# A change to a kernel

A Trainium2 kernel in raw Bass. Each change is traced through the code before it is run; then its result is given, and at the end why.

## The inputs

From the reference program:

~~~python
kernel_name = 'mk_xattn_ffn_d2_seqx_r4_e4c340'
~~~

The reference program's inputs, by name, type and shape:

~~~text
x: float32 [2, 512, 1024]
ctx_4096: float32 [2, 1024, 1024]
L0_xattn_x1_scale: float32 [1]
L0_xattn_x1_zp: float32 [1]
L0_xattn_x2_scale: float32 [1]
L0_xattn_x2_zp: float32 [1]
L0_ffn_gate_w: float32 [8, 1024]
L0_ffn_base_w: float32 [1024, 1024]
L0_ffn_base_b: float32 [1024]
L0_ffn_lora_A: float32 [8, 16, 1024]
L0_ffn_lora_B: float32 [8, 1024, 16]
L1_ffn_lora_A: float32 [8, 16, 1024]
L1_ffn_lora_B: float32 [8, 1024, 16]
L1_ffn_W: float32 [1024, 1024]
L1_ffn_bias: float32 [1024]
L1_ffn_lora_weights: float32 [8]
~~~

## The kernel

This version passes the check below. Parts that the changes do not touch are left out, as marked.

~~~python
from concourse import mybir
from contextlib import ExitStack
F32 = mybir.dt.float32
F32R = mybir.dt.float32r
BF16 = mybir.dt.bfloat16
U32 = mybir.dt.uint32
ALU = mybir.AluOpType
ACT = mybir.ActivationFunctionType
AX = mybir.AxisListType
def two_layer_kernel(nc, x, ctx, ctx_t, q_scalars, gate_t, w0_t, b0, a0_t, bb0_t, a1, bb1_t, w1_t, b1, lora_w, out):
    P = nc.NUM_PARTITIONS
    BATCHES, ROWS, D = x.shape
    KT = D // P
    TILES = ROWS // P
    HALF = D // 2
    KH = KT // 2
    EXPERTS, RANK = 8, 16
    ER = EXPERTS * RANK
    LOW = ER + EXPERTS
    TOP = 2
    SCALING = 2.0
    EPS = 1e-5
    QMAX = 255.0
    MID = 128.0
    MAGIC = 12582912.0
    QMM, FFN0, QK, PV, FFN1 = STAGES = range(5)
    JOBS = len(STAGES) * TILES
    RAW = 3
    SEQ = []
# ... lines 30 to 35 left out
    N = len(SEQ)
    POS = {j: n for n, j in enumerate(SEQ)}
    def rank(*stages):
        of = [n for n in range(N) if SEQ[n][1] in stages]
        return {n: i for i, n in enumerate(of)}
    nth = {s: rank(s) for s in STAGES}
# ... lines 42 to 44 left out
    NEXT_NORM = {QMM: FFN0, FFN0: QK, PV: FFN1}
    PREV_SUM = {v: k for k, v in NEXT_NORM.items()}
    def norm_no(n):
        b, s, t = SEQ[n]
        return nth[QMM][n] if s == QMM else nth_normed[POS[b, PREV_SUM[s], t]]
    LOAD_X = {POS[j]: (b, t) for b in range(1, BATCHES) for t, j in enumerate(
        [(b - 1, FFN1, 1), (b - 1, FFN1, 2), (b - 1, FFN1, 3), (b, FFN0, 0)])}
    NORM_X = {POS[j]: (b, t) for b in range(1, BATCHES) for t, j in enumerate(
        [(b - 1, FFN1, 1), (b - 1, FFN1, 2), (b, QMM, 1), (b, QMM, 2)])}
    NORM_X |= {POS[0, QMM, 2]: (0, 3)}
    is_quant = lambda n: 0 <= n < N and SEQ[n][1] == QMM
    MAKE_FIRST = [n + 1 if n + 1 < N and not is_quant(n) else None for n in range(N)]
    MAKE_LAST = [n + 2 if n + 2 < N and is_quant(n + 1) else None for n in range(N)]
    TRANSPOSE_AT = [KT - 2 if n == 0 else 0 if is_quant(n) else KH for n in range(N)]
    LOAD_BIAS = {POS[j]: (b, s) for b in range(BATCHES) for s, j in ((FFN0, (b, QMM, 1)), (FFN1, (b, QK, 0)))}
    def lot(m, b, first, count):
        return [(m, b, k) for k in range(first, first + count)]
    window_units = {n: [] for n in range(N)}
    first_units = {POS[0, QMM, 0]: [0], POS[0, QMM, 1]: [1], POS[0, QMM, 2]: [2], POS[0, FFN0, 0]: [3, 4, 5, 6, 7]}
    for b in range(BATCHES):
        plan = [((b, QMM, 1), [("lora0a", b, 0), ("lora0b", b, 0)]),
                ((b, FFN0, 1), lot("kt", b, 0, 3)), ((b, FFN0, 2), lot("kt", b, 3, 3)), ((b, FFN0, 3), lot("kt", b, 6, 2)),
                ((b, QK, 0), lot("v", b, 0, 3)), ((b, QK, 1), lot("v", b, 3, 3)), ((b, QK, 2), lot("v", b, 6, 2)),
                ((b, QK, 3), [("lora1a", b, 0), ("lora1b", b, 0)] if b == 0 else []),
                ((b, PV, 0), lot("w1", b, 0, 3)), ((b, PV, 1), lot("w1", b, 3, 3)), ((b, PV, 2), lot("w1", b, 6, 2))]
        if b + 1 < BATCHES:
            plan += [((b, PV, 3), lot("q2", b + 1, 0, 2)), ((b, FFN1, 0), lot("q2", b + 1, 2, 4)),
                     ((b, FFN1, 1), lot("q2", b + 1, 6, 2) + lot("w0", b + 1, 0, 2)),
                     ((b, FFN1, 2), lot("w0", b + 1, 2, 3)), ((b, FFN1, 3), lot("w0", b + 1, 5, 3))]
        for j, lots in plan:
            window_units[POS[j]] += lots
    units = [u for n in range(N) for u in window_units[n]]
    unit_no = {u: i for i, u in enumerate(units)}
    es = ExitStack()
    with es:
        at = [(nc.sbuf_base + 31) // 32 * 32]
        size = {F32: 4, F32R: 4, BF16: 2, U32: 4}
        def place(name, shape, dt, over=None):
            if over is None:
                over = at[0]
                n = size[dt]
                for d in shape[1:]:
                    n *= d
                at[0] += (n + 31) // 32 * 32
            return nc.alloc_sbuf_tensor_at(name, shape, dt, offset=over), over
        x_sb, _ = place("x_sb", [P, TILES, D], F32)
        r0_hi, _ = place("r0_hi", [P, KT, D], F32R)
        r0_lo, _ = place("r0_lo", [P, KT, D], F32R)
        r1_hi, r1_hi_at = place("r1_hi", [P, KT, D], F32R)
        r1_lo, r1_lo_at = place("r1_lo", [P, KT, D], F32R)
        first_ctx, _ = place("first_ctx", [P, KT, D], F32, over=r1_hi_at)
        first_w0, _ = place("first_w0", [P, KT, D], F32, over=r1_lo_at)
# ... lines 97 to 100 left out
        q2, _ = place("q2", [P, KT, D], BF16, over=e_at)
# ... lines 102 to 110 left out
        col_term, _ = place("col_term", [P, D], F32)
        bias, _ = place("bias", [P, D], F32)
# ... lines 113 to 120 left out
        def cols(n=1):
            free[0] += n
            assert free[0] <= 112
            return small[:, free[0] - n:free[0]]
# ... lines 125 to 131 left out
        q_scale, q_shift, q_mean, row_term = cols(), cols(), cols(), cols(TILES)
# ... lines 133 to 135 left out
        acc = es.enter_context(nc.psum_tensor("acc", [P, 2, D], F32))
        tp = es.enter_context(nc.psum_tensor("tp", [P, 2, HALF], F32))
        low_ps = es.enter_context(nc.psum_tensor("low_ps", [P, HALF], F32))
        lowt_ps = es.enter_context(nc.psum_tensor("lowt_ps", [P, HALF], F32))
        sem = lambda name: es.enter_context(nc.semaphore(name))
# ... lines 141 to 148 left out
        bias_in = sem("bias_in")
        out_done = [sem(f"out_done{t}") for t in range(TILES)]
        consts_ready = sem("consts_ready")
        pool_step = sem("pool_step")
        input_rstd_ready = sem("input_rstd_ready")
        rstd_ready = sem("rstd_ready")
        x_added = sem("x_added")
        dve_step = sem("dve_step")
        scalars_ready = sem("scalars_ready")
        coef_ready = sem("coef_ready")
        input_var_ready = sem("input_var_ready")
        var_ready = sem("var_ready")
        rows_ready = sem("rows_ready")
        q1_ready = sem("q1_ready")
        lo_done = sem("lo_done")
        first_lo = sem("first_lo")
        unit_lo = sem("unit_lo")
        folded = sem("folded")
        gate_lo = sem("gate_lo")
        acc_free = sem("acc_free")
        col_term_ready = sem("col_term_ready")
        max_ready = sem("max_ready")
# ... lines 171 to 173 left out
        table_loaded = sem("table_loaded")
        first_hi = sem("first_hi")
        unit_hi = sem("unit_hi")
        gate_hi = sem("gate_hi")
        y1_ready = sem("y1_ready")
        row_term_ready = sem("row_term_ready")
        x_row_added = sem("x_row_added")
        hi_done = sem("hi_done")
        exp_done = sem("exp_done")
        gap_exp_ready = sem("gap_exp_ready")
        lowt_hi_done = sem("lowt_hi_done")
        tr_done = sem("tr_done")
        acc_done = sem("acc_done")
# ... lines 187 to 191 left out
        def unit_dest(m, k):
            if m in dest:
                return dest[m][0][:, k, :], dest[m][1][:, k, :]
            if m in ("lora0a", "lora1a"):
                return a_parts[:, :, 0, 0:ER], a_parts[:, :, 1, 0:ER]
            return bb_hi[:, :], bb_lo[:, :]
        def unit_raw(u):
            m, slot = units[u][0], raw[:, u % RAW, :]
            if m in ("lora0a", "lora1a"):
                return slot.rearrange("p (k e) -> p k e", k=KT)
            return slot
        w1_folded = nc.dram_tensor("w1_folded", [D, D], F32).ap()
        def folds(m, b):
            return m == "w1" and b == 0
        def stored_count(k):
            slot = [unit_no["w1", 0, i] % RAW for i in range(k + 1)]
            return 16 * slot.count(slot[k])
        def unit_source(m, b, k):
            r = slice(k * P, (k + 1) * P)
            if m == "w1" and b:
                return w1_folded[r, :]
            return {"kt": ctx_t[b, r, :], "v": ctx[b, r, :], "q2": ctx[b, r, :], "w1": w1_t[r, :], "w0": w0_t[r, :],
                    "lora0a": a0_t, "lora0b": bb0_t, "lora1a": a1, "lora1b": bb1_t}[m]
        def last_reader(m, b):
            last = TILES - 1
            if m in ("lora0a", "lora0b", "kt"):
                return POS[b - 1, FFN1, last] if b else None
            if m in ("v", "lora1a", "lora1b"):
                return POS[b, FFN0, last]
            if m == "w1":
                return POS[b, QK, last]
            return POS[b - 1, PV, last] if m == "w0" else None
        block = es.enter_context(nc.Block())
        @block.sync
        def _(sp):
            def load_x(t):
                sp.dma_start(x_sb[:, t, :], x[0, t * P:(t + 1) * P, :]).then_inc(x_in[t], 16)
            sp.dma_start(scalars, q_scalars.partition_broadcast(P)).then_inc(scalars_in, 16)
            load_x(0)
            for k in range(KT):
                sp.dma_start(first_ctx[:, k, :], ctx[0, k * P:(k + 1) * P, :]).then_inc(first_ctx_in[k], 16)
                if k == KH - 1:
                    load_x(1)
            load_x(2)
            for k in range(KH):
                sp.dma_start(first_w0[:, k, :], w0_t[k * P:(k + 1) * P, :]).then_inc(first_w0_in[k], 16)
            sp.dma_start(coef_raw, lora_w).then_inc(coef_in, 16)
            sp.dma_start(gate_raw[:, :, :], gate_t).then_inc(gate_in, 16)
            for u in range(2):
                m, b, k = units[u]
                sp.dma_start(raw[:, u % RAW, :], unit_source(m, b, k)).then_inc(raw_in[u % RAW], 16)
            load_x(3)
            for k in range(KH, KT):
                sp.dma_start(first_w0[:, k, :], w0_t[k * P:(k + 1) * P, :]).then_inc(first_w0_in[k], 16)
            for u, (m, b, k) in enumerate(units[2:], 2):
                if u >= RAW:
# ... lines 248 to 251 left out
                if m == "w1" and b and k == 0:
                    for ok in range(KT):
                        sp.wait_ge(folded_stored[unit_no["w1", 0, ok] % RAW], stored_count(ok))
                sp.dma_start(raw[:, u % RAW, :], unit_source(m, b, k)).then_inc(raw_in[u % RAW], 16)
        @block.gpsimd
        def _(pool):
            steps = [0]
            def own(ins):
                steps[0] += 1
                ins.then_inc(pool_step, 1)
                pool.wait_ge(pool_step, steps[0])
            own(nc.gpsimd.memset(ident[:, :], 0.0))
            own(nc.gpsimd.affine_select(out=ident[:, :], in_=ident[:, :], compare_op=ALU.not_equal, fill=1.0,
# ... lines 265 to 270 left out
            own(last)
            nc.gpsimd.memset(top_w, 0.0).then_inc(consts_ready, 1)
            def inverse_deviation(n):
                _, s, t = SEQ[n]
                pool.wait_ge(input_var_ready if s == QMM else var_ready, norm_no(n) + 1)
                power = nc.gpsimd.tensor_tensor(out=rstd[:, t:t + 1], in0=var_eps[:, t:t + 1], in1=minus_half, op=ALU.pow)
                if s != QMM:
                    power.then_inc(rstd_ready, 1)
                    return
                own(power)
                if nth[QMM][n]:
                    pool.wait_ge(y1_ready, nth[QMM][n])
                own(nc.gpsimd.tensor_tensor(out=q_scale, in0=rstd[:, t:t + 1], in1=inv_s1, op=ALU.mult))
                own(nc.gpsimd.tensor_tensor(out=q_mean, in0=mv[:, 2 * t:2 * t + 1], in1=q_scale, op=ALU.mult))
                nc.gpsimd.tensor_tensor(out=q_shift, in0=z1, in1=q_mean, op=ALU.subtract).then_inc(input_rstd_ready, 1)
            def add_vector(n):
                _, s, t = SEQ[n]
                if s == QMM:
                    pool.wait_ge(x_row_added, nth[QMM][n] + 1)
                    pool.wait_ge(col_term_ready, SEQ[n][0] + 1)
                else:
                    pool.wait_ge(rows_ready, nth_float[n] + 1)
                    pool.wait_ge(bias_in, 16 * (2 * SEQ[n][0] + (1 if s == FFN0 else 2)))
                nc.gpsimd.tensor_tensor(out=x_sb[:, t, :], in0=x_sb[:, t, :], in1=(col_term if s == QMM else bias)[:, :],
                                        op=ALU.add).then_inc(x_added, 1)
            pool.wait_ge(scalars_ready, 1)
            inverse_deviation(POS[0, QMM, 0])
            inverse_deviation(POS[0, QMM, 1])
            inverse_deviation(POS[0, QMM, 2])
            for n in range(N):
                if n and SEQ[n - 1][1] in NEXT_NORM:
                    b, s, t = SEQ[n - 1]
                    inverse_deviation(POS[b, NEXT_NORM[s], t])
                if n in nth_added:
                    add_vector(n)
                if n in NORM_X:
                    b, t = NORM_X[n]
                    inverse_deviation(POS[b, QMM, t])
        @block.vector
        def _(dve):
            steps = [0]
            def own(ins):
                steps[0] += 1
                ins.then_inc(dve_step, 1)
                dve.wait_ge(dve_step, steps[0])
            def norm_stats(n):
                _, s, t = SEQ[n]
                ready = input_var_ready if s == QMM else var_ready
                st = stats.rearrange("p (h c) -> p h c", h=2)
                nc.vector.bn_stats(out=st[:, 0, :], in_=x_sb[:, t, 0:HALF])
                own(nc.vector.bn_stats(out=st[:, 1, :], in_=x_sb[:, t, HALF:D]))
                own(nc.vector.bn_aggr(out=mv[:, 2 * t:2 * t + 2], in_=st))
                nc.vector.tensor_scalar(var_eps[:, t:t + 1], mv[:, 2 * t + 1:2 * t + 2], EPS, None,
                                        ALU.add).then_inc(ready, 1)
                dve.wait_ge(ready, norm_no(n) + 1)
            def round_q(dst, v):
                own(nc.vector.tensor_scalar(v, v, MAGIC, MAGIC, ALU.add, ALU.max))
                return nc.vector.tensor_scalar(dst, v, MAGIC + QMAX, MAGIC + MID, ALU.min, ALU.subtract)
            def make_rows(n):
                b, s, t = SEQ[n]
                if s == QMM:
                    if nth[QMM][n]:
                        before = [m for m in range(n) if SEQ[m][1] == QMM][-1]
                        dve.wait_ge(tr_done, 2 * before + 2)
                        dve.wait_ge(row_term_ready, nth[QMM][n])
                    dve.wait_ge(y1_ready, nth[QMM][n] + 1)
                    round_q(q1[:, :], rows[:, :]).then_inc(q1_ready, 1)
                    return
                if n:
                    if SEQ[n - 1][1] == QMM:
                        dve.wait_ge(q1_ready, nth[QMM][n - 1] + 1)
                    else:
                        dve.wait_ge(tr_done, 2 * (n - 1) + 2)
                if s == PV:
                    nc.vector.tensor_scalar(rows[:, :], e_sb[:, t, :], e_inv[:, t:t + 1], None,
                                            ALU.mult).then_inc(rows_ready, 1)
                    return
                dve.wait_ge(rstd_ready, norm_no(n) + 1)
                nc.vector.tensor_scalar(rows[:, :], x_sb[:, t, :], mv[:, 2 * t:2 * t + 1], rstd[:, t:t + 1],
                                        ALU.subtract, ALU.mult).then_inc(rows_ready, 1)
            def split_low_half(n):
                for h in range(2):
                    ks = slice(h * KH, (h + 1) * KH)
                    dve.wait_ge(hi_done, 2 * n + h + 1)
                    nc.vector.tensor_tensor(out=rt_lo[:, n % 2, ks, :],
                                            in0=tp[:, h, :].rearrange("p (k r) -> p k r", k=KH),
                                            in1=rt_hi[:, n % 2, ks, :].bitcast(F32),
                                            op=ALU.subtract).then_inc(lo_done, 1)
            def fold_unit(u):
                m, b, k = units[u]
                dve.wait_ge(raw_in[u % RAW], 16 * (u // RAW + 1))
                dve.wait_ge(fold_done, k + 1)
                for h, ps in enumerate((low_ps, lowt_ps)):
                    part = raw[:, u % RAW, h * HALF:(h + 1) * HALF]
                    both = nc.vector.tensor_tensor(out=part, in0=ps[:, :], in1=part, op=ALU.add)
                both.then_inc(folded, 1)
            def do_unit(u):
# ... lines 368 to 370 left out
                if m == "q2":
                    dve.wait_ge(rows_ready, nth_float[POS[b - 1, PV, k // 2]] + 1)
                    round_q(q2[:, k, :], src).then_inc(unit_lo, 1)
                    return
                hi, lo = unit_dest(m, k)
# ... lines 376 to 378 left out
                if m == "lora1b":
                    dve.wait_ge(coef_ready, 1)
                    nc.vector.scalar_tensor_tensor(out=lo, in0=src, scalar=coef, in1=hi.bitcast(F32),
                                                   op0=ALU.mult, op1=ALU.subtract).then_inc(unit_lo, 1)
                else:
                    nc.vector.tensor_tensor(out=lo, in0=src, in1=hi.bitcast(F32), op=ALU.subtract).then_inc(unit_lo, 1)
                if m == "lora0a":
                    dve.wait_ge(gate_hi, b + 1)
                    nc.vector.tensor_tensor(out=a_parts[:, :, 1, ER:], in0=gate_raw[:, :, :],
                                            in1=a_parts[:, :, 0, ER:].bitcast(F32), op=ALU.subtract).then_inc(gate_lo, 1)
            def do_first_unit(k):
                dve.wait_ge(first_hi, KT + k + 1)
                nc.vector.tensor_tensor(out=r0_lo[:, k, :], in0=first_w0[:, k, :], in1=r0_hi[:, k, :].bitcast(F32),
                                        op=ALU.subtract).then_inc(first_lo, 1)
            def column_term(b):
                if b:
                    dve.wait_ge(x_added, nth_added[POS[b - 1, QMM, TILES - 1]] + 1)
                dve.wait_ge(colsum_done, b + 1)
                nc.vector.tensor_scalar(col_term[:, 0:HALF], low_ps[:, :], col_add, col_f, ALU.add, ALU.mult)
                nc.vector.tensor_scalar(col_term[:, HALF:D], lowt_ps[:, :], col_add, col_f, ALU.add,
                                        ALU.mult).then_inc(col_term_ready, 1)
            def take_sums(n):
                b, s, t = SEQ[n]
                dve.wait_ge(acc_done, n + 1)
                a, xt = acc[:, n % 2, :], x_sb[:, t, :]
                if s == QK:
                    own(nc.vector.tensor_reduce(out=neg_max[:, 0:1], in_=a, axis=AX.X, op=ALU.max))
                    if nth[QK][n]:
                        dve.wait_ge(exp_done, nth[QK][n])
                    nc.vector.tensor_scalar(neg_max[:, 1:2], neg_max[:, 0:1], -1.0, None,
                                            ALU.mult).then_inc(max_ready, 1)
                    return
                if s != PV:
                    dve.wait_ge(x_added, nth_added[n] + 1)
                if s == QMM:
                    added = nc.vector.scalar_tensor_tensor(out=xt, in0=a, scalar=s12, in1=xt, op0=ALU.mult, op1=ALU.add)
                else:
                    added = nc.vector.tensor_tensor(out=xt, in0=a, in1=xt, op=ALU.add)
                added.then_inc(acc_free, 1)
                dve.wait_ge(acc_free, n + 1)
                if s != FFN1:
                    norm_stats(POS[b, NEXT_NORM[s], t])
            def invert_sum(n):
                t = SEQ[n][2]
                dve.wait_ge(exp_done, nth[QK][n] + 1)
                nc.vector.reciprocal(e_inv[:, t:t + 1], e_sum[:, t:t + 1]).then_inc(acc_free, 1)
                dve.wait_ge(acc_free, n + 1)
            def low_rank(n):
                s = SEQ[n][1]
                dve.wait_ge(low_done, nth[FFN0][n] + 1)
                if nth[FFN0][n]:
                    dve.wait_ge(lowt_done, nth[FFN0][n])
                own(nc.vector.tensor_copy(low[:, :], low_ps[:, LOW:2 * LOW]))
                own(nc.vector.tensor_tensor(out=low[:, :], in0=low_ps[:, 0:LOW], in1=low[:, :], op=ALU.add))
                logits = low[:, ER:]
                own(nc.vector.max(out=top, in_=logits))
                nc.vector.max_index(out=idx[:, :], in_max=top, in_values=logits)
                nc.vector.tensor_tensor(out=gap, in0=top[:, 1:2], in1=top[:, 0:1], op=ALU.subtract).then_inc(gap_ready, 1)
                dve.wait_ge(gap_ready, nth[FFN0][n] + 1)
                own(nc.vector.tensor_copy(idx_f, idx[:, 0:TOP]))
                dve.wait_ge(gap_exp_ready, nth[FFN0][n] + 1)
                own(nc.vector.tensor_scalar(gap_den, gap_exp, 1.0, None, ALU.add))
                own(nc.vector.reciprocal(top_w[:, 0:1], gap_den))
# ... lines 442 to 452 left out
            def split_low_rank(n):
                dve.wait_ge(lowt_hi_done, nth[FFN0][n] + 1)
                nc.vector.tensor_tensor(out=lowt_lo[:, :], in0=lowt_ps[:, 0:P], in1=lowt_hi[:, :].bitcast(F32),
                                        op=ALU.subtract).then_inc(lowt_lo_done, 1)
            dve.wait_ge(scalars_in, 16)
            nc.vector.reciprocal(inv_s1, s1)
# ... lines 459 to 463 left out
            nc.vector.tensor_tensor(out=col_f, in0=s12, in1=col_f, op=ALU.mult)
            nc.vector.tensor_scalar(col_add, d2, float(D), None, ALU.mult).then_inc(scalars_ready, 1)
            dve.wait_ge(scalars_ready, 1)
            dve.wait_ge(x_in[0], 16)
            norm_stats(POS[0, QMM, 0])
            for k in range(KT):
                if k == 2:
                    make_rows(0)
                if k == 4:
                    dve.wait_ge(x_in[1], 16)
                    norm_stats(POS[0, QMM, 1])
                if k == KT - 1:
                    make_rows(1)
                dve.wait_ge(first_hi, k + 1)
                round_q(q2[:, k, :], first_ctx[:, k, :]).then_inc(first_lo, 1)
            dve.wait_ge(x_in[2], 16)
            norm_stats(POS[0, QMM, 2])
            dve.wait_ge(consts_ready, 1)
            for n in range(N):
                b, s, t = SEQ[n]
                nxt = n + 1
                todo = [(do_first_unit, k) for k in first_units.get(n, [])]
                for m, ub, k in window_units[n]:
                    if folds(m, ub):
                        todo.append((fold_unit, unit_no[m, ub, k]))
                    todo.append((do_unit, unit_no[m, ub, k]))
                def some(keep):
                    while len(todo) > keep:
                        do, u = todo.pop(0)
                        do(u)
                if SEQ[n - 1] == (0, QMM, 0):
                    column_term(0)
                if n:
                    take_sums(n - 1)
                if b and (s, t) == (QMM, 0):
                    column_term(b)
                if MAKE_FIRST[n]:
                    make_rows(MAKE_FIRST[n])
                if s == FFN0:
                    some(max(len(todo) - 1, 0))
                    low_rank(n)
                if n and SEQ[n - 1][1] == QK:
                    invert_sum(n - 1)
                if s == PV:
                    some(max(len(todo) - 1, 0) if len(todo) < 3 else len(todo) - 1)
                elif s != QMM:
                    some(0 if n in first_units or len(todo) == 1 else len(todo) // 2)
                if nxt < N and SEQ[nxt][1] != QMM:
                    split_low_half(nxt)
                if s == FFN0:
                    split_low_rank(n)
                if MAKE_LAST[n] and is_quant(n):
                    make_rows(MAKE_LAST[n])
                some(0)
                if MAKE_LAST[n] and not is_quant(n):
                    make_rows(MAKE_LAST[n])
                if n in NORM_X:
                    nb, nt = NORM_X[n]
                    dve.wait_ge(x_in[nt], 16 * (nb + 1))
                    norm_stats(POS[nb, QMM, nt])
            take_sums(N - 1)
        @block.scalar
        def _(act):
            def scale_rows(n):
                t = SEQ[n][2]
                act.wait_ge(input_rstd_ready, nth[QMM][n] + 1)
                if n:
                    if SEQ[n - 1][1] == QMM:
                        act.wait_ge(q1_ready, nth[QMM][n - 1] + 1)
                    else:
                        act.wait_ge(tr_done, 2 * (n - 1) + 2)
                nc.scalar.activation(rows[:, :], x_sb[:, t, :], ACT.Identity, bias=q_shift,
                                     scale=q_scale).then_inc(y1_ready, 1)
            def add_row_term(n):
                t = SEQ[n][2]
                act.wait_ge(tr_done, 2 * n + 2)
                nc.scalar.activation(q1[:, :], q1[:, :], ACT.Copy, scale=row_f,
                                     accum_out=row_term[:, t:t + 1]).then_inc(row_term_ready, 1)
                act.wait_ge(row_term_ready, nth[QMM][n] + 1)
                nc.scalar.activation(x_sb[:, t, :], x_sb[:, t, :], ACT.Identity,
                                     bias=row_term[:, t:t + 1]).then_inc(x_row_added, 1)
            def split_high_half(n):
                s = SEQ[n][1]
                for h in range(2):
                    ks = slice(h * KH, (h + 1) * KH)
                    act.wait_ge(tr_done, 2 * n + h + 1)
                    if s == QMM:
                        src = tp[:, h, 0:HALF // 2].bitcast(BF16).rearrange("p (k r) -> p k r", k=KH)
                        dst = q1_t[n % 2][:, ks, :]
                    else:
                        src = tp[:, h, :].rearrange("p (k r) -> p k r", k=KH)
                        dst = rt_hi[:, n % 2, ks, :]
                    nc.scalar.activation(dst, src, ACT.Copy).then_inc(hi_done, 1)
            def do_unit(u):
                m, b, k = units[u]
                src = unit_raw(u)
                act.wait_ge(raw_in[u % RAW], 16 * (u // RAW + 1))
                if folds(m, b):
                    act.wait_ge(folded, k + 1)
                    act.dma_start(w1_folded[k * P:(k + 1) * P, :], src).then_inc(folded_stored[u % RAW], 16)
                reader = last_reader(m, b)
                if reader is not None:
                    act.wait_ge(acc_done, reader + 1)
                if m == "kt" and b == 0:
                    act.wait_ge(first_lo, 2 * KT)
                if m == "q2":
                    nc.scalar.activation(src, src, ACT.Identity, bias=z2, scale=inv_s2).then_inc(unit_hi, 1)
                    return
                hi, _ = unit_dest(m, k)
                if m == "lora1b":
                    act.wait_ge(coef_ready, 1)
                scale = coef if m == "lora1b" else 1.0
                nc.scalar.activation(hi, src, ACT.Copy, scale=scale).then_inc(unit_hi, 1)
                if m == "lora0a":
                    act.wait_ge(gate_in, 16)
                    nc.scalar.activation(a_parts[:, :, 0, ER:], gate_raw[:, :, :], ACT.Copy).then_inc(gate_hi, 1)
            def do_first_unit(k):
                act.wait_ge(first_w0_in[k], 16)
                nc.scalar.activation(r0_hi[:, k, :], first_w0[:, k, :], ACT.Copy).then_inc(first_hi, 1)
            def exponentials(n):
                t = SEQ[n][2]
                act.wait_ge(max_ready, nth[QK][n] + 1)
                nc.scalar.activation(e_sb[:, t, :], acc[:, n % 2, :], ACT.Exp, bias=neg_max[:, 1:2],
                                     accum_out=e_sum[:, t:t + 1]).then_inc(exp_done, 1)
            def load_bias(b, s):
                if (b, s) != (0, FFN0):
                    last = (b - 1, FFN1, TILES - 1) if s == FFN0 else (b, FFN0, TILES - 1)
                    act.wait_ge(x_added, nth_added[POS[last]] + 1)
                act.dma_start(bias[:, :], (b0 if s == FFN0 else b1).partition_broadcast(P)).then_inc(bias_in, 16)
            def store(n):
                b, _, t = SEQ[n]
                act.wait_ge(acc_free, n + 1)
                act.dma_start(out[b, t * P:(t + 1) * P, :], x_sb[:, t, :]).then_inc(out_done[t], 16)
            act.wait_ge(consts_ready, 1)
            nc.scalar.activation(gap_exp, minus_half, ACT.Exp).then_inc(table_loaded, 1)
            act.wait_ge(scalars_ready, 1)
            for k in range(KT):
                if k == 1:
                    scale_rows(0)
                if k == 5:
                    split_high_half(0)
                    add_row_term(0)
                if k == 6:
                    scale_rows(1)
                act.wait_ge(first_ctx_in[k], 16)
                nc.scalar.activation(first_ctx[:, k, :], first_ctx[:, k, :], ACT.Identity, bias=z2,
                                     scale=inv_s2).then_inc(first_hi, 1)
            for n in range(N):
                b, s, t = SEQ[n]
                nxt = n + 1
                todo = [(do_unit, unit_no[u]) for u in window_units[n]] + [(do_first_unit, k) for k in first_units.get(n, [])]
                def some(keep):
                    while len(todo) > keep:
                        do, u = todo.pop(0)
                        do(u)
# ... lines 619 to 624 left out
                if s == FFN0:
                    some(max(len(todo) - 1, 0))
                    act.wait_ge(gap_ready, nth[FFN0][n] + 1)
                    nc.scalar.activation(gap_exp, gap, ACT.Exp).then_inc(gap_exp_ready, 1)
                if s == PV:
                    some(max(len(todo) - 1, 0) if folds("w1", b) else len(todo) // 2)
                elif s != QMM:
                    some(0 if n in first_units or len(todo) == 1 else len(todo) // 2)
                if nxt < N:
                    split_high_half(nxt)
                    if is_quant(nxt):
                        add_row_term(nxt)
                if n in LOAD_BIAS:
                    load_bias(*LOAD_BIAS[n])
                if n in LOAD_X:
                    lb, lt = LOAD_X[n]
                    act.wait_ge(out_done[lt], 16 * lb)
                    act.dma_start(x_sb[:, lt, :], x[lb, lt * P:(lt + 1) * P, :]).then_inc(x_in[lt], 16)
                if s == FFN0:
                    act.wait_ge(lowt_done, nth[FFN0][n] + 1)
                    nc.scalar.activation(lowt_hi[:, :], lowt_ps[:, 0:P], ACT.Copy).then_inc(lowt_hi_done, 1)
                if MAKE_LAST[n] and is_quant(MAKE_LAST[n]):
# ... lines 647 to 649 left out
            for t in range(TILES):
                act.wait_ge(out_done[t], 16 * BATCHES)
        @block.tensor
        def _(pe):
            def transposes(n):
                s = SEQ[n][1]
                if s == QMM:
                    pe.wait_ge(q1_ready, nth[QMM][n] + 1)
                else:
                    pe.wait_ge(rows_ready, nth_float[n] + 1)
                for h in range(2):
                    for i in range(KH):
                        k = h * KH + i
                        if s == QMM:
                            dst = tp[:, h, 0:HALF // 2].bitcast(BF16)[:, i * P:(i + 1) * P]
                            last = nc.tensor.transpose(dst, q1[:, k * P:(k + 1) * P], ident16[:, :])
                        else:
                            last = nc.tensor.transpose(tp[:, h, i * P:(i + 1) * P],
                                                       rows[:, k * P:(k + 1) * P], ident[:, :])
                    last.then_inc(tr_done, 1)
            def matrix_ready(s, b, k):
                if s == FFN0 and b == 0:
                    pe.wait_ge(first_lo, KT + k + 1)
                elif s == QMM and b == 0:
                    pe.wait_ge(first_lo, k + 1)
                else:
                    m = {QMM: "q2", FFN0: "w0", QK: "kt", PV: "v", FFN1: "w1"}[s]
                    pe.wait_ge(unit_lo, unit_no[m, b, k] + 1)
            def rows_split(n, h):
                if SEQ[n][1] == QMM:
                    pe.wait_ge(hi_done, 2 * n + h + 1)
                else:
                    pe.wait_ge(lo_done, 2 * nth_float[n] + h + 1)
            def column_sums(b, k):
                for h, dst in enumerate((low_ps, lowt_ps)):
                    last = nc.tensor.matmul(dst[:, :], ones16[:, :], q2[:, k, h * HALF:(h + 1) * HALF],
                                            start=(k == 0), stop=(k == KT - 1))
                if k == KT - 1:
                    last.then_inc(colsum_done, 1)
            PASSES = ((0, 0), (0, 1), (1, 0))
            def fold(k):
                if k == 0:
                    pe.wait_ge(unit_lo, unit_no["lora1b", 0, 0] + 1)
                else:
                    pe.wait_ge(folded, k)
                for h, dst in enumerate((low_ps, lowt_ps)):
                    for i, (l, r) in enumerate(PASSES):
                        last = nc.tensor.matmul(dst[:, :], a_parts[:, k, l, 0:P], (bb_hi, bb_lo)[r][:, h * HALF:(h + 1) * HALF],
                                                start=(i == 0), stop=(i == 2))
                last.then_inc(fold_done, 1)
            pe.wait_ge(consts_ready, 1)
            transposes(0)
            for n in range(N):
# ... lines 703 to 712 left out
                if n >= 2:
                    pe.wait_ge(acc_free, n - 1)
                for k in range(KT):
                    if k == TRANSPOSE_AT[n] and n + 1 < N:
# ... lines 717 to 722 left out
                    if s == QMM:
                        if n == 0:
                            column_sums(b, k)
                        for h in range(2):
                            last = nc.tensor.matmul(acc[:, p, h * HALF:(h + 1) * HALF], q1_t[p][:, k, :],
                                                    q2[:, k, h * HALF:(h + 1) * HALF], start=(k == 0), stop=(k == KT - 1))
                        continue
                    if to_fold and k % 3 == 0:
                        fold(to_fold.pop(0))
                    end = k == KT - 1 and s != FFN0
                    for i, (l, r) in enumerate(PASSES):
                        for h in range(2):
                            last = nc.tensor.matmul(acc[:, p, h * HALF:(h + 1) * HALF], left[l][:, p, k, :],
                                                    right[r][:, k, h * HALF:(h + 1) * HALF],
                                                    start=(k == 0 and i == 0), stop=(end and i == 2))
                    if s == FFN0 and k == 1:
                        rows_split(n, 1)
                        if t == 0:
                            pe.wait_ge(unit_lo, unit_no["lora0a", b, 0] + 1)
                            pe.wait_ge(gate_lo, b + 1)
                            pe.wait_ge(col_term_ready, b + 1)
                        for kk in range(KT):
                            nc.tensor.matmul(low_ps[:, 0:2 * LOW], rt_hi[:, p, kk, :],
# ... lines 746 to 750 left out
                    if s == FFN0 and k == KT - 2:
                        pe.wait_ge(low_ready, nth[FFN0][n] + 1)
                        nc.tensor.transpose(lowt_ps[:, 0:P], low_s[:, :], ident[:, :]).then_inc(lowt_done, 1)
                if s == FFN0:
                    if t == 0:
                        pe.wait_ge(unit_lo, unit_no["lora0b", b, 0] + 1)
                    pe.wait_ge(lowt_lo_done, nth[FFN0][n] + 1)
                    lt = (lowt_hi, lowt_lo)
                    for i, (l, r) in enumerate(PASSES):
                        for h in range(2):
                            last = nc.tensor.matmul(acc[:, p, h * HALF:(h + 1) * HALF], lt[l][:, :],
                                                    (bb_hi, bb_lo)[r][:, h * HALF:(h + 1) * HALF], start=False, stop=(i == 2))
                last.then_inc(acc_done, 1)
def kernel(x, ctx_4096, L0_xattn_x1_scale, L0_xattn_x1_zp, L0_xattn_x2_scale, L0_xattn_x2_zp, L0_ffn_gate_w,
           L0_ffn_base_w, L0_ffn_base_b, L0_ffn_lora_A, L0_ffn_lora_B, L1_ffn_lora_A, L1_ffn_lora_B, L1_ffn_W,
           L1_ffn_bias, L1_ffn_lora_weights):
    import numpy as np
    import concourse.bacc as bacc
    from concourse.bass_utils import run_bass_kernel_spmd
    P = 128
    c = np.ascontiguousarray
    def k_tiles(m):
        m = np.asarray(m)
        return c(m.reshape(-1, P, m.shape[1]).transpose(1, 0, 2).reshape(P, -1))
    lora_a_t = lambda a: k_tiles(np.asarray(a).reshape(-1, a.shape[2]).T)
    lora_b_t = lambda a: c(np.asarray(a).transpose(0, 2, 1).reshape(-1, a.shape[1]))
    rank = L1_ffn_lora_A.shape[1]
    arrays = {
        "x": c(x), "ctx": c(ctx_4096), "ctx_t": c(np.asarray(ctx_4096).transpose(0, 2, 1)),
        "q_scalars": np.concatenate([L0_xattn_x1_scale, L0_xattn_x1_zp, L0_xattn_x2_scale, L0_xattn_x2_zp]),
        "gate_t": k_tiles(np.asarray(L0_ffn_gate_w).T), "w0_t": c(np.asarray(L0_ffn_base_w).T), "b0": c(L0_ffn_base_b),
        "a0_t": lora_a_t(L0_ffn_lora_A), "bb0_t": lora_b_t(L0_ffn_lora_B),
        "a1": c(np.asarray(L1_ffn_lora_A).reshape(-1, L1_ffn_lora_A.shape[2])), "bb1_t": lora_b_t(L1_ffn_lora_B),
        "w1_t": c(np.asarray(L1_ffn_W).T), "b1": c(L1_ffn_bias),
        "lora_w": c(np.repeat(np.asarray(L1_ffn_lora_weights), rank).reshape(-1, 1)),
    }
    nc = bacc.Bacc("TRN2", target_bir_lowering=False, num_devices=1, dynamic_dma_scratch_size=1024)
    dram = {n: nc.dram_tensor(n, a.shape, mybir.dt.from_np(a.dtype), kind="ExternalInput").ap() for n, a in arrays.items()}
    out = nc.dram_tensor("out", arrays["x"].shape, mybir.dt.float32, kind="ExternalOutput").ap()
    g = dram["gate_t"].rearrange("p (k e) -> p k e", e=L0_ffn_gate_w.shape[0])
    two_layer_kernel(nc, dram["x"], dram["ctx"], dram["ctx_t"], dram["q_scalars"], g,
                     dram["w0_t"], dram["b0"], dram["a0_t"], dram["bb0_t"], dram["a1"], dram["bb1_t"], dram["w1_t"],
                     dram["b1"], dram["lora_w"], out)
    got = run_bass_kernel_spmd(nc, [arrays], core_ids=[0])
    return got.results[0]["out"]
~~~

## The check

Each version is built for the chip and then run in the instruction-level simulator with its race detector on. The run must end, and the outputs must be finite and agree with the reference within bounds. A version can fail by a data race, a semaphore race, a deadlock, NaN or inf, wrong values, a read of memory that it has not written, or a refusal by the build. The simulator fills memory that was never written with NaN and refuses most reads of bytes that still belong to an earlier tile. The race detector takes semaphore waits and drains, with what follows from them, as order. Queue order serves between TensorE's matmuls and transposes, except in the row-tile case below; on another engine it does not order a compute instruction's write after an earlier compute instruction's read, whatever the distance. It also counts as data races, when nothing orders them, two engines on one PSUM bank and 32-partition quadrant, reads included; two matmuls from different row tiles of one tiling mode into one bank and quadrant; and two Pool instructions in which different Q7 cores both read or both write the same 16 partitions, the cores being counted from each operand's start partition. A wait on an engine's compute instruction covers its earlier compute instructions. Most reads of SBUF or PSUM bytes last written under another tensor's name are refused, padding included.

## Change 1, to the kernel above

~~~diff
--- before.py
+++ after.py
@@ -55,22 +55,23 @@
     is_quant = lambda n: 0 <= n < N and SEQ[n][1] == QMM
     MAKE_FIRST = [n + 1 if n + 1 < N and not is_quant(n) else None for n in range(N)]
     MAKE_LAST = [n + 2 if n + 2 < N and is_quant(n + 1) else None for n in range(N)]
-    TRANSPOSE_AT = [KT - 2 if n == 0 else 0 if is_quant(n) else KH for n in range(N)]
+    TRANSPOSE_AT = [KT - 2 if n == 0 else KT if n <= 2 else 0 if is_quant(n) else KH for n in range(N)]
     LOAD_BIAS = {POS[j]: (b, s) for b in range(BATCHES) for s, j in ((FFN0, (b, QMM, 1)), (FFN1, (b, QK, 0)))}
     def lot(m, b, first, count):
         return [(m, b, k) for k in range(first, first + count)]
     window_units = {n: [] for n in range(N)}
-    first_units = {POS[0, QMM, 0]: [0], POS[0, QMM, 1]: [1], POS[0, QMM, 2]: [2], POS[0, FFN0, 0]: [3, 4, 5, 6, 7]}
+    first_units = {POS[0, QMM, 0]: [0], POS[0, QMM, 1]: [1], POS[0, QMM, 2]: [2, 3], POS[0, FFN0, 0]: [4, 5, 6, 7]}
+    POOL_W0 = [0, 1, 2, 3, 5, 7]
     for b in range(BATCHES):
         plan = [((b, QMM, 1), [("lora0a", b, 0), ("lora0b", b, 0)]),
                 ((b, FFN0, 1), lot("kt", b, 0, 3)), ((b, FFN0, 2), lot("kt", b, 3, 3)), ((b, FFN0, 3), lot("kt", b, 6, 2)),
                 ((b, QK, 0), lot("v", b, 0, 3)), ((b, QK, 1), lot("v", b, 3, 3)), ((b, QK, 2), lot("v", b, 6, 2)),
                 ((b, QK, 3), [("lora1a", b, 0), ("lora1b", b, 0)] if b == 0 else []),
-                ((b, PV, 0), lot("w1", b, 0, 3)), ((b, PV, 1), lot("w1", b, 3, 3)), ((b, PV, 2), lot("w1", b, 6, 2))]
+                *[((b, PV, t), lot("w1", b, 2 * t, 2)) for t in range(TILES)]]
         if b + 1 < BATCHES:
-            plan += [((b, PV, 3), lot("q2", b + 1, 0, 2)), ((b, FFN1, 0), lot("q2", b + 1, 2, 4)),
-                     ((b, FFN1, 1), lot("q2", b + 1, 6, 2) + lot("w0", b + 1, 0, 2)),
-                     ((b, FFN1, 2), lot("w0", b + 1, 2, 3)), ((b, FFN1, 3), lot("w0", b + 1, 5, 3))]
+            plan += [((b, FFN1, 0), lot("q2", b + 1, 0, 5)),
+                     ((b, FFN1, 1), lot("q2", b + 1, 5, 3) + lot("w0", b + 1, 0, 1)),
+                     ((b, FFN1, 2), lot("w0", b + 1, 1, 4)), ((b, FFN1, 3), lot("w0", b + 1, 5, 3))]
         for j, lots in plan:
             window_units[POS[j]] += lots
     units = [u for n in range(N) for u in window_units[n]]
@@ -153,6 +154,7 @@
         input_rstd_ready = sem("input_rstd_ready")
         rstd_ready = sem("rstd_ready")
         x_added = sem("x_added")
+        first_w0_pool = sem("first_w0_pool")
         dve_step = sem("dve_step")
         scalars_ready = sem("scalars_ready")
         coef_ready = sem("coef_ready")
@@ -161,7 +163,8 @@
         rows_ready = sem("rows_ready")
         q1_ready = sem("q1_ready")
         lo_done = sem("lo_done")
-        first_lo = sem("first_lo")
+        first_q2 = sem("first_q2")
+        first_w0_lo = sem("first_w0_lo")
         unit_lo = sem("unit_lo")
         folded = sem("folded")
         gate_lo = sem("gate_lo")
@@ -232,7 +235,8 @@
                 sp.dma_start(first_ctx[:, k, :], ctx[0, k * P:(k + 1) * P, :]).then_inc(first_ctx_in[k], 16)
                 if k == KH - 1:
                     load_x(1)
-            load_x(2)
+                if k == KT - 2:
+                    load_x(2)
             for k in range(KH):
                 sp.dma_start(first_w0[:, k, :], w0_t[k * P:(k + 1) * P, :]).then_inc(first_w0_in[k], 16)
             sp.dma_start(coef_raw, lora_w).then_inc(coef_in, 16)
@@ -285,14 +289,19 @@
                 nc.gpsimd.tensor_tensor(out=q_shift, in0=z1, in1=q_mean, op=ALU.subtract).then_inc(input_rstd_ready, 1)
             def add_vector(n):
                 _, s, t = SEQ[n]
+                xt = x_sb[:, t, :]
                 if s == QMM:
                     pool.wait_ge(x_row_added, nth[QMM][n] + 1)
                     pool.wait_ge(col_term_ready, SEQ[n][0] + 1)
                 else:
                     pool.wait_ge(rows_ready, nth_float[n] + 1)
                     pool.wait_ge(bias_in, 16 * (2 * SEQ[n][0] + (1 if s == FFN0 else 2)))
-                nc.gpsimd.tensor_tensor(out=x_sb[:, t, :], in0=x_sb[:, t, :], in1=(col_term if s == QMM else bias)[:, :],
+                nc.gpsimd.tensor_tensor(out=xt, in0=xt, in1=(col_term if s == QMM else bias)[:, :],
                                         op=ALU.add).then_inc(x_added, 1)
+            def do_first_unit(k):
+                pool.wait_ge(first_hi, KT + k + 1)
+                nc.gpsimd.tensor_tensor(out=r0_lo[:, k, :], in0=first_w0[:, k, :], in1=r0_hi[:, k, :].bitcast(F32),
+                                        op=ALU.subtract).then_inc(first_w0_pool, 1)
             pool.wait_ge(scalars_ready, 1)
             inverse_deviation(POS[0, QMM, 0])
             inverse_deviation(POS[0, QMM, 1])
@@ -303,6 +312,9 @@
                     inverse_deviation(POS[b, NEXT_NORM[s], t])
                 if n in nth_added:
                     add_vector(n)
+                for k in first_units.get(n, []):
+                    if k in POOL_W0:
+                        do_first_unit(k)
                 if n in NORM_X:
                     b, t = NORM_X[n]
                     inverse_deviation(POS[b, QMM, t])
@@ -389,7 +401,7 @@
             def do_first_unit(k):
                 dve.wait_ge(first_hi, KT + k + 1)
                 nc.vector.tensor_tensor(out=r0_lo[:, k, :], in0=first_w0[:, k, :], in1=r0_hi[:, k, :].bitcast(F32),
-                                        op=ALU.subtract).then_inc(first_lo, 1)
+                                        op=ALU.subtract).then_inc(first_w0_lo, 1)
             def column_term(b):
                 if b:
                     dve.wait_ge(x_added, nth_added[POS[b - 1, QMM, TILES - 1]] + 1)
@@ -467,22 +479,22 @@
             dve.wait_ge(x_in[0], 16)
             norm_stats(POS[0, QMM, 0])
             for k in range(KT):
-                if k == 2:
+                if k == 1:
                     make_rows(0)
                 if k == 4:
                     dve.wait_ge(x_in[1], 16)
                     norm_stats(POS[0, QMM, 1])
-                if k == KT - 1:
+                if k == KT - 2:
                     make_rows(1)
                 dve.wait_ge(first_hi, k + 1)
-                round_q(q2[:, k, :], first_ctx[:, k, :]).then_inc(first_lo, 1)
+                round_q(q2[:, k, :], first_ctx[:, k, :]).then_inc(first_q2, 1)
             dve.wait_ge(x_in[2], 16)
             norm_stats(POS[0, QMM, 2])
             dve.wait_ge(consts_ready, 1)
             for n in range(N):
                 b, s, t = SEQ[n]
                 nxt = n + 1
-                todo = [(do_first_unit, k) for k in first_units.get(n, [])]
+                todo = [(do_first_unit, k) for k in first_units.get(n, []) if k not in POOL_W0]
                 for m, ub, k in window_units[n]:
                     if folds(m, ub):
                         todo.append((fold_unit, unit_no[m, ub, k]))
@@ -491,8 +503,6 @@
                     while len(todo) > keep:
                         do, u = todo.pop(0)
                         do(u)
-                if SEQ[n - 1] == (0, QMM, 0):
-                    column_term(0)
                 if n:
                     take_sums(n - 1)
                 if b and (s, t) == (QMM, 0):
@@ -512,6 +522,8 @@
                     split_low_half(nxt)
                 if s == FFN0:
                     split_low_rank(n)
+                if n == 0:
+                    column_term(0)
                 if MAKE_LAST[n] and is_quant(n):
                     make_rows(MAKE_LAST[n])
                 some(0)
@@ -565,7 +577,8 @@
                 if reader is not None:
                     act.wait_ge(acc_done, reader + 1)
                 if m == "kt" and b == 0:
-                    act.wait_ge(first_lo, 2 * KT)
+                    act.wait_ge(first_w0_lo, KT - len(POOL_W0))
+                    act.wait_ge(first_w0_pool, len(POOL_W0))
                 if m == "q2":
                     nc.scalar.activation(src, src, ACT.Identity, bias=z2, scale=inv_s2).then_inc(unit_hi, 1)
                     return
@@ -600,10 +613,11 @@
             for k in range(KT):
                 if k == 1:
                     scale_rows(0)
+                if k == 3:
+                    split_high_half(0)
+                if k == 4:
+                    add_row_term(0)
                 if k == 5:
-                    split_high_half(0)
-                    add_row_term(0)
-                if k == 6:
                     scale_rows(1)
                 act.wait_ge(first_ctx_in[k], 16)
                 nc.scalar.activation(first_ctx[:, k, :], first_ctx[:, k, :], ACT.Identity, bias=z2,
@@ -669,9 +683,12 @@
                     last.then_inc(tr_done, 1)
             def matrix_ready(s, b, k):
                 if s == FFN0 and b == 0:
-                    pe.wait_ge(first_lo, KT + k + 1)
+                    if k in POOL_W0:
+                        pe.wait_ge(first_w0_pool, POOL_W0.index(k) + 1)
+                    else:
+                        pe.wait_ge(first_w0_lo, k - sum(i < k for i in POOL_W0) + 1)
                 elif s == QMM and b == 0:
-                    pe.wait_ge(first_lo, k + 1)
+                    pe.wait_ge(first_q2, k + 1)
                 else:
                     m = {QMM: "q2", FFN0: "w0", QK: "kt", PV: "v", FFN1: "w1"}[s]
                     pe.wait_ge(unit_lo, unit_no[m, b, k] + 1)
@@ -727,7 +744,7 @@
                             last = nc.tensor.matmul(acc[:, p, h * HALF:(h + 1) * HALF], q1_t[p][:, k, :],
                                                     q2[:, k, h * HALF:(h + 1) * HALF], start=(k == 0), stop=(k == KT - 1))
                         continue
-                    if to_fold and k % 3 == 0:
+                    if to_fold and k % KH == 1:
                         fold(to_fold.pop(0))
                     end = k == KT - 1 and s != FFN0
                     for i, (l, r) in enumerate(PASSES):
@@ -735,7 +752,7 @@
                             last = nc.tensor.matmul(acc[:, p, h * HALF:(h + 1) * HALF], left[l][:, p, k, :],
                                                     right[r][:, k, h * HALF:(h + 1) * HALF],
                                                     start=(k == 0 and i == 0), stop=(end and i == 2))
-                    if s == FFN0 and k == 1:
+                    if s == FFN0 and k == (KH if n == POS[0, FFN0, 0] else 1):
                         rows_split(n, 1)
                         if t == 0:
                             pe.wait_ge(unit_lo, unit_no["lora0a", b, 0] + 1)
@@ -761,6 +778,8 @@
                             last = nc.tensor.matmul(acc[:, p, h * HALF:(h + 1) * HALF], lt[l][:, :],
                                                     (bb_hi, bb_lo)[r][:, h * HALF:(h + 1) * HALF], start=False, stop=(i == 2))
                 last.then_inc(acc_done, 1)
+                if TRANSPOSE_AT[n] == KT:
+                    transposes(n + 1)
 def kernel(x, ctx_4096, L0_xattn_x1_scale, L0_xattn_x1_zp, L0_xattn_x2_scale, L0_xattn_x2_zp, L0_ffn_gate_w,
            L0_ffn_base_w, L0_ffn_base_b, L0_ffn_lora_A, L0_ffn_lora_B, L1_ffn_lora_A, L1_ffn_lora_B, L1_ffn_W,
            L1_ffn_bias, L1_ffn_lora_weights):
~~~

### Trace

**1. Hunks in order.**
- `TRANSPOSE_AT`: n=1 and n=2 become KT=8 (tp banks).
- `first_units` regrouped; `POOL_W0 = [0,1,2,3,5,7]` added.
- w1 lots become two per PV tile; q2 and w0 lots shift (window_units, raw ring, unit_no).
- New semaphore `first_w0_pool`; `first_lo` splits into `first_q2` and `first_w0_lo`.
- SP: `load_x(2)` issued after first_ctx 6.
- Pool: `xt` alias, new `do_first_unit` writing r0_lo.
- DVE: `make_rows(0)` at k=1, `make_rows(1)` at k=6; `column_term(0)` at the end of window 0; todo filtered.
- ACT: kt guard; `split_high_half(0)` at k=3, `add_row_term(0)` at 4, `scale_rows(1)` at 5.
- PE: `matrix_ready`, fold at `k % KH == 1`, low-rank products at k=KH for the first FFN0, trailing `transposes(n + 1)`.

**2. Job order.** The lines filling SEQ are left out. `NORM_X` puts x tile 3's statistics in window QMM 2. Were SEQ[3] QMM 3, `MAKE_LAST[1]` would need its rows one window before those statistics. The printed tables therefore fit n=0,1,2 as QMM 0,1,2, n=3 as FFN0 0, and QMM 3 after it.

**3. Does the prologue deadlock?** ACT k=0 gives first_hi 1, then `scale_rows(0)` at k=1 waits input_rstd_ready 1, which rests on statistics DVE made before its loop. DVE rounds q2 0, then at k=1 `make_rows(0)` waits y1_ready 1: available. q1_ready 1 lets PE run `transposes(0)`, tr_done becomes 2, and ACT's split at k=3 and `add_row_term(0)` at k=4 proceed. DVE at k=4 needs first_hi 4 beforehand, from ACT k=3, and makes input_var_ready 2. ACT k=5 needs input_rstd_ready 2 from Pool, whose y1_ready 1 wait is met. DVE k=6 follows first_hi 6, and y1_ready 2 and row_term_ready 1 precede that on ACT. There is no cycle.

**4. Races in that prologue.** `add_row_term(0)` overwrites x_sb tile 0, read by `scale_rows(0)` and by bn_stats. Its `act.wait_ge(tr_done, 2 * n + 2)` follows q1_ready, which follows y1_ready, so both reads are ordered. q1 is rewritten by DVE only after `row_term_ready` 1 and tr_done 2. `load_x(2)` has no wait and only changes its issue place.

**5. column_term(0).** It waits `colsum_done` 1, which PE raises at n=0, k=7. PE's transposes(1) at k=6 needs q1_ready 2, already made in the DVE prologue. Pool's `add_vector(0)` waits col_term_ready 1, and `take_sums(0)` comes a window later. The low-rank products, the next writers of low_ps, are preceded by `pe.wait_ge(col_term_ready, b + 1)`. That closes the bank.

**6. Trailing transposes.** For n=1, PE ends its matmuls, then `transposes(2)` waits q1_ready 3, from `make_rows(2)` in DVE window 0. That needs row_term_ready 2 and y1_ready 3, from ACT window 0 (the scale call lies in left-out lines). For n=2, `transposes(3)` waits rows_ready 1, from window 1, which needs rstd_ready 1. Pool reaches that after unit 0 (first_hi 9), and ACT makes it in window 0. DVE window 2 blocks in `split_low_half(3)` on hi_done 7, while PE n=2's matmuls need acc_free 1 and ACT's hi_done 5 and 6. No loop appears.

Could tp be overwritten early? PE's second-half matmuls from k=4 read q1_t, so hi_done 2n+2 must already be waited; the exact call is in lines left out. The new place is after all eight k steps, past those reads. q1_t[0], written for n=2, was read by PE at n=0; tr_done 5 comes from a later PE instruction, and matmuls complete in program order.

**7. first_w0 counts.** ACT makes units 0 to 7 in ascending order, so first_hi is KT+k+1 for each. Pool makes 0,1,2,3,5,7, raising its semaphore to 1..6. DVE makes 4,6, raising its own to 1,2. `matrix_ready` asks: k=0 pool 1; k=3 pool 4; k=4 DVE 4-4+1=1; k=5 pool 5; k=6 DVE 6-5+1=2; k=7 pool 6. All agree, and each semaphore has one incrementing engine.

**8. Window 3.** DVE todo is [4,6]; `some(max(len(todo) - 1, 0))` performs 4, then low_rank waits low_done. ACT likewise performs 4 and waits gap_ready. PE must reach its low-rank products at k=4: units 0 to 3 from Pool in windows 0 to 2, and unit 4. With the old k=1 placement kept for later FFN0 tiles, `k == (KH if ...)` only delays this one. Afterwards ACT does 5,6,7, Pool 5 and 7, DVE 6. low_ready at k=6 comes from the completed low_rank. Pool's wait on first_hi 16 holds nothing that PE k=4 needs.

**9. Overlay guard.** kt overwrites first_ctx through r1_hi and first_w0 through r1_lo. ACT waits `first_w0_lo` 2 and `first_w0_pool` 6. Is first_ctx still covered without first_q2? DVE units 4 and 6 issue after all q2 rounding, and the check says that a wait on an engine's compute instruction covers its earlier compute instructions. DVE's r1_lo write reads the ACT-written hi; its wait line is left out, but unit_hi carries the order. Pool's first_w0 reads are inside the ACT wait.

**10. Pool operand legality.** `nc.gpsimd.tensor_tensor` takes two SBUF operands from partition 0, F32 views, with an F32R output of 4 bytes. No PSUM is involved. All operands start at one partition, so each Q7 core stays on its own 16. The Trainium skill's GPSIMD page lists elementwise work as slow, not illegal. It does not say how Pool rounds into F32R; this residual risk stays open.

**11. Folds.** KH=4, so folds run at k=1 and 5, two per PV tile, against two w1 units; the `to_fold` filling is left out. PV 0: fold(0), DVE performs one fold_unit (todo 4, keep 3), ACT one unit. transposes(n+1) at k=4 feeds the splits; fold(1) at k=5 waits folded 1, already made. DVE then finishes do, fold, do. PV 3 ends with fold_done 8, and FFN1's w1 7 is prepared in that window. fold(2t) waits folded 2t from the preceding window. Eight folds in total.

**12. q2 and w0 shifts.** q2 units 5+3 still end in FFN1 1, and each waits `rows_ready` for PV k//2 before overwriting e_sb. w0 counts 1+4+3=8, all after PV 3. stored_count follows the new unit numbers; SP's ring waits are partly left out. w1 units remain consecutive, as before. low_ps reuse by later column sums needs a q2 unit_lo, later on DVE than the last fold.

**13. Forecast.** No fault was followed to an end. The riskiest new access is Pool's read of first_w0 and write of r0_lo, closed by `pool.wait_ge(first_hi, KT + k + 1)` before it and by `act.wait_ge(first_w0_pool, len(POOL_W0))` and PE's `POOL_W0.index(k) + 1` after. The remaining doubt is the left-out PE lines and Pool's F32R output. A pass is expected.

Verdict before the run: it passes the check (chance of passing: 84 in 100).

### Result

The version passed the check.

## Why change 1 passed

A near version was refused by the build:

~~~text
ValueError: I-309: Engine Pool is invalid for TensorScalarPtr instruction. Must be DVE. A scalar_tensor_tensor runs only on the Vector engine (DVE), and the compiler refuses the program. Use nc.vector.scalar_tensor_tensor
  line 807, in kernel: two_layer_kernel(nc, dram["x"], dram["ctx"], dram["ctx_t"], dram["q_scalars"], g,
  line 259, in two_layer_kernel: @block.gpsimd
  line 314, in _: add_vector(n)
  line 295, in add_vector: nc.gpsimd.scalar_tensor_tensor(out=xt, in0=xt, scalar=row_term[:, t:t + 1], in1=col_term[:, :],
~~~

From that version to this one (the hunks that bear on the fault; 3 others are left out):

~~~diff
--- before.py
+++ after.py
@@ -291,12 +292,11 @@
                 xt = x_sb[:, t, :]
                 if s == QMM:
-                    pool.wait_ge(row_term_ready, nth[QMM][n] + 1)
+                    pool.wait_ge(x_row_added, nth[QMM][n] + 1)
                     pool.wait_ge(col_term_ready, SEQ[n][0] + 1)
-                    nc.gpsimd.scalar_tensor_tensor(out=xt, in0=xt, scalar=row_term[:, t:t + 1], in1=col_term[:, :],
-                                                   op0=ALU.add, op1=ALU.add).then_inc(x_added, 1)
                 else:
                     pool.wait_ge(rows_ready, nth_float[n] + 1)
                     pool.wait_ge(bias_in, 16 * (2 * SEQ[n][0] + (1 if s == FFN0 else 2)))
-                    nc.gpsimd.tensor_tensor(out=xt, in0=xt, in1=bias[:, :], op=ALU.add).then_inc(x_added, 1)
+                nc.gpsimd.tensor_tensor(out=xt, in0=xt, in1=(col_term if s == QMM else bias)[:, :],
+                                        op=ALU.add).then_inc(x_added, 1)
             def do_first_unit(k):
                 pool.wait_ge(first_hi, KT + k + 1)
@@ -547,9 +547,12 @@
                 nc.scalar.activation(rows[:, :], x_sb[:, t, :], ACT.Identity, bias=q_shift,
                                      scale=q_scale).then_inc(y1_ready, 1)
-            def sum_row(n):
+            def add_row_term(n):
                 t = SEQ[n][2]
                 act.wait_ge(tr_done, 2 * n + 2)
                 nc.scalar.activation(q1[:, :], q1[:, :], ACT.Copy, scale=row_f,
                                      accum_out=row_term[:, t:t + 1]).then_inc(row_term_ready, 1)
+                act.wait_ge(row_term_ready, nth[QMM][n] + 1)
+                nc.scalar.activation(x_sb[:, t, :], x_sb[:, t, :], ACT.Identity,
+                                     bias=row_term[:, t:t + 1]).then_inc(x_row_added, 1)
             def split_high_half(n):
                 s = SEQ[n][1]
~~~

The new work on Pool is where this could most easily have broken: which instruction Pool is given, and who orders its bytes. `add_vector` keeps a plain `nc.gpsimd.tensor_tensor(out=xt, in0=xt, in1=(col_term if s == QMM else bias)[:, :],`. The per-row term is added beforehand on ACT by `nc.scalar.activation(x_sb[:, t, :], x_sb[:, t, :], ACT.Identity,` with `bias=row_term[:, t:t + 1]`, and Pool waits `x_row_added`. The near version folded both additions into `nc.gpsimd.scalar_tensor_tensor`, and the build refused it: "Engine Pool is invalid for TensorScalarPtr instruction. Must be DVE". That rule comes from the message.

The Pool instruction that change 1 adds, in `do_first_unit`, is also a `tensor_tensor`. Its operands are ready after `pool.wait_ge(first_hi, KT + k + 1)`. Its result is taken by PE after `pe.wait_ge(first_w0_pool, POOL_W0.index(k) + 1)`, and its source is released to the kt units after `act.wait_ge(first_w0_pool, len(POOL_W0))`, a count of 6. DVE's two units, 4 and 6, count on `first_w0_lo`, so each semaphore has one incrementing engine.

The trace in hindsight. The forecast was right. Steps 7, 9 and 10 decided it: counts of 6 and 2, the overlay guard, and the Pool operand check. Step 10 named the instruction kind that matters, but not the `scalar_tensor_tensor` form that Pool refuses.

Step 2 inferred the job order from `NORM_X`, and steps 5, 6 and 8 lean on it. Steps 6, 9, 11 and 12 rest partly on left-out lines: the PE split waits, the DVE wait on unit_hi, the `to_fold` filling and the ring waits.

The pass settles for the check the doubts about Pool's F32R output and the unseen PE lines; the chip was not run.

To carry over. When elementwise work moves to Pool, check the instruction form as well as the waits: here a plain tensor_tensor builds on Pool, while scalar_tensor_tensor with a per-partition scalar is refused there.
